# A change to a kernel

A Trainium2 kernel in Tile for eight cores. Each change is traced through the code before it is run; then its result is given, and at the end why.

## The inputs

From the reference program:

~~~python
kernel_name = 'mk_recurrent_d1_jaxref_r4_187eda'
~~~

The reference program's inputs, by name, type and shape, before any split over the cores:

~~~text
L0_attn_x: bfloat16 [2, 2048, 512]
L0_attn_norm_w: bfloat16 [512]
L0_attn_norm_b: bfloat16 [512]
L0_attn_x_proj_w: bfloat16 [256, 512]
L0_attn_dt_proj_w: bfloat16 [512, 128]
L0_attn_dt_proj_b: bfloat16 [512]
L0_attn_A_log: bfloat16 [512, 64]
L0_attn_D_param: bfloat16 [512]
L0_attn_out_proj_w: bfloat16 [512, 512]
L0_ffn_wa: bfloat16 [512, 16]
L0_ffn_rg: bfloat16 [16, 512, 256]
L0_ffn_rgb: bfloat16 [16, 256]
L0_ffn_rw1: bfloat16 [16, 512, 256]
L0_ffn_rb1: bfloat16 [16, 256]
L0_ffn_rw2: bfloat16 [16, 256, 512]
L0_ffn_rb2: bfloat16 [16, 512]
L0_ffn_sg: bfloat16 [2, 512, 256]
L0_ffn_sgb: bfloat16 [2, 256]
L0_ffn_sw1: bfloat16 [2, 512, 256]
L0_ffn_sb1: bfloat16 [2, 256]
L0_ffn_sw2: bfloat16 [2, 256, 512]
L0_ffn_sb2: bfloat16 [2, 512]
~~~

## The kernel

This version passes the check below. Parts that the changes do not touch are left out, as marked.

~~~python
import itertools
from concourse import mybir
import concourse.bass as bass
from concourse.masks import make_identity
from concourse.kernels.custom_comms.mesh import tile_mesh_allgather_device, tile_mesh_alltoall_device
F32 = mybir.dt.float32
BF = mybir.dt.bfloat16
AF = mybir.ActivationFunctionType
ALU = mybir.AluOpType
RG = [list(range(8))]
EPS = 1e-5
NT = 16
NR = 4
ND = 5
E_R, E_S = 16, 2
def input_shard_spec():
    own = ("core_b", "hbm")
    return {
        "L0_attn_dt_proj_w": (own, None),
        "L0_attn_dt_proj_b": (own,),
        "L0_attn_A_log": (own, None),
    }
def kernel(tc, ins, outs):
    nc = tc.nc
    V, A, G, T, S = nc.vector, nc.scalar, nc.gpsimd, nc.tensor, nc.sync
# ... lines 26 to 32 left out
    with tc.sbuf_pool(name="const", bufs=1) as cp, \
         tc.sbuf_pool(name="work", bufs=2) as wp, \
         tc.tile_pool(name="dram", bufs=1, space=bass.MemoryType.DRAM) as dp, \
# ... lines 36 to 38 left out
        def mtile(shape, dtype=F32):
            return psM.tile(shape, dtype, tag="m", name="m")
        xin = {}
        def front_load(i0, n):
            W = n * 128
            xt = wp.tile([128, 2, 512], BF, name="xt")
            xo = wp.tile([128, 2, 128], BF, name="xo")
# ... lines 46 to 54 left out
        xpw = wp.tile([128, 2, 512], BF, name="xpw", tag="big", bufs=1)
        S.dma_start(out=xpw[:], in_=g["attn_x_proj_w"].rearrange("(a p) d -> p a d", p=128))
        xin[0] = front_load(0, 2)
        A.preload_act_table_set("natural_log_exp_and_others")
        ident = cp.tile([128, 128], BF, name="ident")
        make_identity(nc, ident[:])
        ones = cp.tile([1, 128], BF, name="ones")
        V.memset(ones[:], 1.0)
        id3 = cp.tile([128, 192], BF, name="id3")
        V.tensor_copy(id3[:, 0:128], ident[:])
        V.tensor_tensor(id3[:, 128:192], ident[:, 0:64], ident[:, 64:128], op=ALU.add)
        nw = cp.tile([128, 4], BF, name="nw")
        nb = cp.tile([128, 4], BF, name="nb")
        dpar = cp.tile([128, 4], BF, name="dpar")
        for t_, k_ in ((nw, "attn_norm_w"), (nb, "attn_norm_b"), (dpar, "attn_D_param")):
            S.dma_start(out=t_[:], in_=g[k_].rearrange("(k p) -> p k", p=128))
        nwf = cp.tile([128, 4], F32, name="nwf")
        V.tensor_copy(nwf[:], nw[:])
        dparf = cp.tile([128, 4], F32, name="dparf")
        V.tensor_copy(dparf[:], dpar[:])
        wdr = cp.tile([128, 4, 128], BF, name="wdr")
        wB = cp.tile([128, 4, 64], BF, name="wB")
        wCd = cp.tile([128, 4, 2, 64], BF, name="wCd")
        wBd = cp.tile([128, 4, 2, 64], BF, name="wBd")
        wraw = wp.tile([128, 4, 256], BF, name="wraw", tag="xsT", bufs=1)
# ... lines 80 to 92 left out
        bdr = cp.tile([128, 1], F32, name="bdr")
        V.tensor_copy(bdr[:], psb[:, 0:1])
        bBn = cp.tile([128, 1], F32, name="bBn")
        bCn = cp.tile([128, 1], F32, name="bCn")
        bBbc = cp.tile([1, 64], BF, name="bBbc")
# ... lines 98 to 107 left out
        wown = cp.tile([128, 128], BF, name="wown")
        bown = cp.tile([128, 128], BF, name="bown")
        wob = wp.tile([128, 2, 128], BF, name="wob", bufs=1)
        dtb = cp.tile([1, 128], BF, name="dtb")
        S.dma_start(out=wob[:, 0, :], in_=g["attn_norm_w"][bass.ds(qoff, 128)].partition_broadcast(128))
        S.dma_start(out=wob[:, 1, :], in_=g["attn_norm_b"][bass.ds(qoff, 128)].partition_broadcast(128))
        def perm(t2):
            return t2.rearrange("p (h s c) -> p s h c", h=2, s=4)
        for t_, k_ in ((wown, 0), (bown, 1)):
            V.tensor_copy(t_[:].rearrange("p (s h c) -> p s h c", s=4, h=2), perm(wob[:, k_, :]))
        S.dma_start(out=dtb[:], in_=g["attn_dt_proj_b"].unsqueeze(0))
        dtw = wp.tile([128, 128], BF, name="dtw", bufs=1)
        S.dma_start(out=dtw[:], in_=g["attn_dt_proj_w"])
        dtwT = cp.tile([128, 128], BF, name="dtwT")
# ... lines 122 to 124 left out
        dtbp = cp.tile([1, 128], BF, name="dtbp")
        V.tensor_copy(dtbp[:].rearrange("p (s h c) -> p s h c", s=4, h=2), perm(dtb[:]))
        al = wp.tile([128, 64], BF, name="al", bufs=1)
        for s_ in range(4):
            S.dma_start(out=al[32 * s_:32 * s_ + 32, :], in_=g["attn_A_log"].rearrange("(h s c) n -> s h c n", h=2, s=4)[s_])
        ae = wp.tile([128, 64], BF, name="ae", bufs=1)
        A.activation(ae[:], al[:], AF.Exp)
        hm = wp.tile([128, 2, 2], F32, name="hm", bufs=1)
        for gh in range(2):
            V.tensor_reduce(hm[:, gh, :], ident[:].rearrange("p (G g h c) -> p g h G c", G=2, g=2, h=2)[:, gh], axis=mybir.AxisListType.XY, op=ALU.add)
        Ast = cp.tile([128, 2, 128], BF, name="Ast")
        for gh in range(2):
            for h in range(2):
                V.tensor_scalar(Ast[:, gh, 64 * h:64 * h + 64], ae[:], hm[:, gh, h:h + 1], -1.0, op0=ALU.mult, op1=ALU.mult)
        selq = cp.tile([64, 2, 128], BF, name="selq")
# ... lines 140 to 142 left out
        onec = cp.tile([64, 1], BF, name="onec")
        V.memset(onec[:], 1.0)
        bdD = [dp.tile([2, 64 * 4160], BF, name=f"bdD{i}") for i in range(ND)]
        XD = [dp.tile([3, 8, 17408], BF, name=f"XD{i}") for i in range(ND)]
        bcD = [dp.tile([128, 64], BF, name=f"bcD{i}") for i in range(8)]
        zt = wp.tile([128, 512], BF, name="zt", bufs=1)
        G.memset(zt[:], 0.0)
        def zero_fill(i):
            for e in range(3):
                S.dma_start(out=XD[i][e, :, 0:16384].rearrange("g (p f) -> p g f", p=32),
                            in_=zt[0:32].unsqueeze(1).to_broadcast([32, 8, 512]))
            for h in range(2):
                S.dma_start(out=bdD[i][h, 0:64 * 4096].rearrange("(p a f) -> p a f", p=64, a=8),
                            in_=zt[0:64].unsqueeze(1).to_broadcast([64, 8, 512]))
        NB = 8
        Cw = [[cp.tile([128, 64, 32], BF, name=f"Cw{i}_{o}") for o in range(2)] for i in range(1)]
        B2s = cp.tile([128, NB, 128], BF, name="B2s")
# ... lines 160 to 163 left out
        Hb = [cp.tile([128, 2 + 4096], BF, name=f"H{i}") for i in range(2)]
        p1 = cp.tile([128, 4096], BF, name="p1")
        for i in range(2):
            G.memset(Hb[i][:, 0:2], 0.0)
        carry0 = cp.tile([128, 2, 16], BF, name="carry0")
        V.memset(carry0[:], 0.0)
        def rstd(var, n, both, nm):
            v1 = wp.tile([128, n], F32, name=nm + "v1")
            V.tensor_scalar(v1[:], var, EPS, None, op0=ALU.add)
            if both:
                rv = wp.tile([128, n], F32, name=nm + "rv")
                V.reciprocal(rv[:], v1[:])
                V.tensor_tensor(rv[:], rv[:], var, op=ALU.mult)
                V.scalar_tensor_tensor(v1[:], rv[:], EPS, v1[:], op0=ALU.add, op1=ALU.mult)
            ln = wp.tile([128, n], F32, name=nm + "ln")
            A.activation(ln[:], v1[:], AF.Ln)
            r = wp.tile([128, n], F32, name=nm + "r")
            A.activation(r[:], ln[:], AF.Exp, scale=-0.5)
            return r
        fr = {}
        def front(i0, n):
            xt, xo = xin.pop(i0) if i0 in xin else front_load(i0, n)
            W = n * 128
            st = wp.tile([128, 4, 6], F32, name="st")
            mv = wp.tile([128, 4, 2], F32, name="mv")
            for j in range(n):
                V.bn_stats(st[:, j, :], xt[:, j, :])
                V.bn_aggr(mv[:, j, :], st[:, j, :])
            yield
            r = rstd(mv[:, 0:n, 1], n, True, "f")
            yield
            xs = xt
            xso = wp.tile([128, 2, 128], BF, name="xso")
            for j in range(n):
                V.tensor_scalar(xs[:, j, :], xt[:, j, :], mv[:, j, 0:1], r[:, j:j + 1], op0=ALU.subtract, op1=ALU.mult)
                V.tensor_scalar(xso[:, j, :].rearrange("p (s h c) -> p s h c", s=4, h=2), perm(xo[:, j, :]), mv[:, j, 0:1], r[:, j:j + 1], op0=ALU.subtract, op1=ALU.mult)
                yield
            xsT = wp.tile([128, 4, 256], BF, name="xsT", bufs=1)
            ps = mtile([128, 4, 256], BF)
            for j in range(n):
                for k in range(4):
                    T.transpose(ps[:, k, j * 128:(j + 1) * 128], xs[:, j, k * 128:(k + 1) * 128], ident[:])
            A.activation(xsT[:, :, 0:W], ps[:, :, 0:W], AF.Copy)
            if i0 >= 2 and i0 + n < NT:
                xin[i0 + n] = front_load(i0 + n, 2)
            yield
            ps = mtile([128, 2, 256])
            Bn = wp.tile([128, 2, 64], BF, name="Bn", bufs=3)
            drT = wp.tile([128, 256], BF, name="drT", bufs=1)
# ... lines 213 to 220 left out
            G.tensor_tensor(xso[:, 0:n, :], xso[:, 0:n, :], wown[:].unsqueeze(1).to_broadcast([128, n, 128]), op=ALU.mult)
            G.tensor_tensor(xso[:, 0:n, :], xso[:, 0:n, :], bown[:].unsqueeze(1).to_broadcast([128, n, 128]), op=ALU.add)
            ps = mtile([128, 256])
            for k in range(4):
                T.matmul(ps[:, 0:W], wCd[:, k, :, :].rearrange("p h n -> p (h n)"), xsT[:, k, 0:W], start=(k == 0), stop=(k == 3))
            Cn = wp.tile([128, 256], BF, name="Cn", bufs=3)
# ... lines 227 to 229 left out
            for j in range(n):
                for k in range(4):
                    for h in range(2):
                        T.matmul(psq[64 * h:64 * h + 64, j, :], xsT[:, k, j * 128 + 64:j * 128 + 128], wB[:, k, :], start=(k == 0), stop=False)
                for h in range(2):
                    T.matmul(psq[64 * h:64 * h + 64, j, :], ones[:, 0:64], bBbc[:], start=False, stop=True)
            b0 = i0 % NB
            for h in range(2):
# ... lines 238 to 240 left out
            for j in range(n):
                T.matmul(psz[:, j, :], drT[:, j * 128:(j + 1) * 128], dtwT[:], start=True, stop=False)
                T.matmul(psz[:, j, :], ones[:], dtbp[:], start=False, stop=True)
            rz = wp.tile([128, 2, 128], F32, name="rz", bufs=1)
            A.activation(rz[:, 0:n, :], psz[:, 0:n, :], AF.Relu)
            nz = wp.tile([128, 2, 128], F32, name="nz", bufs=1)
            A.activation(nz[:, 0:n, :], psz[:, 0:n, :], AF.Abs)
            bcp = wp.tile([64, 2, 64], BF, name="bcp", bufs=1)
# ... lines 249 to 255 left out
            qs = wp.tile([64, 2], F32, name="qs", bufs=4)
# ... lines 257 to 259 left out
            dt = wp.tile([128, 2, 128], BF, name="dt", bufs=1)
            V.tensor_tensor(dt[:, 0:n, :], rz[:, 0:n, :], nz[:, 0:n, :], op=ALU.add)
            dtx = wp.tile([128, 2, 128], BF, name="dtx", bufs=4)
# ... lines 263 to 268 left out
            dtD = wp.tile([128, 2, 256], BF, name="dtD")
# ... lines 270 to 285 left out
        def fl(t4):
            return t4[:].rearrange("p G c t -> p (G c) t")
        def mine(k):
            return fr[k // 2], 16 * (k % 2)
        def load_X(i):
            X = wp.tile([128, 3, 1024], BF, name="X", bufs=2)
            for e in range(3):
                S.dma_start(out=X[:, e, :], in_=XD[i % ND][e, :, 0:16384].rearrange("g (c f) -> g c f", c=16))
            return X
        def load(i, X=None):
            X = X or load_X(i)
            bd = wp.tile([128, 64, 64], BF, name="bd", bufs=2)
            for h in range(2):
                S.dma_start(out=bd[64 * h:64 * h + 64].rearrange("p t c -> p (t c)"), in_=bdD[i % ND][h, 0:64 * 4096].rearrange("(p f) -> p f", p=64))
            bd_t[i] = bd, X
        def pre_u1(k):
            i, gh = k // 2, k % 2
            bc = wp.tile([128, 2, 16, 64], BF, name="bc")
            src = bcD[i % 8][:].rearrange("(G r) t -> G r t", G=2)
            for h in range(2):
                r0 = 32 * gh + 16 * h
                S.dma_start(out=bc[64 * h:64 * h + 64].rearrange("p G c t -> p G (c t)"),
                            in_=src[:, r0:r0 + 16, :].rearrange("G r t -> G (r t)").partition_broadcast(64))
            hst.setdefault(k, {})["bc"] = bc
        def do_u1(k):
            qs, Bn, Cn, j, B2, dtx = fr[k // 2]
            bc = hst[k].pop("bc")
            u1 = wp.tile([128, 2, 16, 64], BF, name="u1", bufs=2)
            (V if k < 2 else G).tensor_tensor(fl(u1), fl(bc), Bn[:, j, :].unsqueeze(1).to_broadcast([128, 32, 64]), op=ALU.mult)
            hst.setdefault(k, {})["u1"] = u1
        def expo(k, e, jb):
            i, gh = k // 2, k % 2
            if jb == 0:
                hst.setdefault(k, {})[e] = wp.tile([128, 2, 16, 64], BF, name=f"E{e}", bufs=(2, 1, 2)[e])
            Eo = hst[k][e]
            X = bd_t[i][1]
            pa = psA.tile([128, 2, 512], F32, name="pa")
            for Gi in range(2):
                r0 = 64 * Gi
                T.matmul(pa[:, Gi, :], Ast[r0:r0 + 64, gh, :], X[r0:r0 + 64, e, jb * 512:(jb + 1) * 512], start=True, stop=True)
            A.activation(Eo[:, :, jb * 8:jb * 8 + 8, :].rearrange("p G c t -> p G (c t)"), pa[:], AF.Exp)
        def mmul(k):
            d = hst[k]
            V.tensor_tensor(fl(d["u1"]), fl(d[1]), fl(d["u1"]), op=ALU.mult)
            d["m"] = d["u1"]
        def mcorr(k):
            d = hst[k]
            corr = wp.tile([128, 2, 16], BF, name="corr")
            if k >= 2:
                o0 = 1 + (k % 2) * 2048
                d["cin"] = Hb[(k // 2 - 1) % 2][:, o0:o0 + 2048].rearrange("p (G c t) -> p G c t", G=2, c=16)[:, :, :, 63]
            else:
                d["cin"] = carry0[:]
            V.tensor_tensor(corr[:], d[2][:, :, :, 0], d["cin"], op=ALU.mult)
            V.memset(d[2][:, :, :, 0], 0.0)
            d["corr"] = corr
        def pvm(k, b8):
            d = hst[k]
            i, gh = k // 2, k % 2
            Gi, jb = b8 // 2, b8 % 2
            js = slice(jb * 8, jb * 8 + 8)
            cb = Gi * 32 + gh * 16 + jb * 8
            pv = psV.tile([128, 8, 64], F32, name="pv")
            T.matmul(pv[:], fr[i][4], bd_t[i][0][:, :, cb:cb + 8].rearrange("p t c -> p c t"), start=True, stop=False)
            T.matmul(pv[:].rearrange("p c t -> p (c t)"), ident[:], d["m"][:, Gi, js, :].rearrange("p c t -> p (c t)"), start=False, stop=False)
            T.matmul(pv[:, :, 0], ident[:], d["corr"][:, Gi, js], start=False, stop=True)
            d["pv", b8] = pv
        def scan(k, b8):
            d = hst[k]
            Gi, jb = b8 // 2, b8 % 2
            o0 = 1 + (k % 2) * 2048 + b8 * 512
            V.tensor_tensor_scan(Hb[k // 2 % 2][:, o0:o0 + 512],
                                 d[2][:, Gi, jb * 8:jb * 8 + 8, :].rearrange("p c t -> p (c t)"),
                                 d.pop(("pv", b8))[:].rearrange("p c t -> p (c t)"), initial=0.0, op0=ALU.mult, op1=ALU.add)
        def p1f(k):
            d = hst[k]
            H = Hb[k // 2 % 2]
            o0 = (k % 2) * 2048
            pk = p1[:, o0:o0 + 2048]
            V.tensor_tensor(pk, d[0][:].rearrange("p G c t -> p (G c t)"), H[:, o0:o0 + 2048], op=ALU.mult)
            V.tensor_tensor(pk.rearrange("p (G c t) -> p G c t", G=2, c=16)[:, :, :, 0], d[0][:, :, :, 0], d["cin"], op=ALU.mult)
            hst.pop(k)
        def ccopy(i):
            qs, Bn, Cn, j, B2, dtx = fr[i]
            for o in range(2):
                for h in range(2):
                    dst = Cw[0][o][64 * h:64 * h + 64].rearrange("p (a t) m -> p a (t m)", a=4)[:, :, h:h + 15 * 34 + 1:34]
                    G.tensor_copy(dst, Cn[64 * h:64 * h + 64, j * 128 + 64 * o:j * 128 + 64 * o + 64].rearrange("p (a b) -> p a b", a=4))
        cst = {}
        def contract(i, o):
            qs, Bn, Cn, j, B2, dtx = fr[i]
            rd = i // 4
            if o:
                if i % 4 == 0:
                    ysb_t[rd] = wp.tile([128, 8, 64], BF, name="ysb", bufs=4)
                Sq = wp.tile([64, 2, 128], BF, name="Sq")
                V.tensor_scalar(Sq[:], selq[:], qs[:, j:j + 1], None, op0=ALU.mult)
                cst[i] = Sq, mtile([128, 2, 64])
            Sq, py = cst[i]
            def at(base, t):
                return base.rearrange("p (gh G c t) -> p G gh c t", gh=2, G=2, c=16)[:, :, :, :, t]
            src = Hb[i % 2][:, 1:4097] if o else p1[:]
            if not o:
                for h in range(2):
                    T.matmul(py[:, 0, :], Sq[:, h, :], dtx[0:64, j, :].rearrange("p (s h c) -> p h s c", s=4, h=2)[:, h],
                             start=(h == 0), stop=False, skip_group_check=True)
            for b in range(16):
                for a in range(4):
                    t = a * 16 + b
                    T.matmul(py[32 * a:32 * a + 32, o, :], Cw[0][o][:, t, :], at(src, t),
                             start=(b == 0 and o == 1), stop=(b == 15), skip_group_check=True)
            if not o:
                A.activation(ysb_t[rd][:, 2 * (i % 4):2 * (i % 4) + 2, :], py[:], AF.Copy)
                cst.pop(i)
                if i + 1 < NT:
                    ccopy(i + 1)
        LAST = 2 * NT - 1
        def cycle(k):
            ct = k > 0 and k % 2 == 0
            i = k // 2 - 1
            nx, nx2 = k < LAST, k + 2 <= LAST
            if nx2:
                pre_u1(k + 2)
            if nx:
                expo(k + 1, 2, 0)
            scan(k, 0)
            fs()
            pvm(k, 2)
            if nx:
                expo(k + 1, 2, 1)
            scan(k, 1)
            if ct:
                contract(i, 1)
            pvm(k, 3)
            bs()
            if nx:
                expo(k + 1, 0, 0)
                mmul(k + 1)
            if nx2:
                do_u1(k + 2)
            fs()
            if nx:
                expo(k + 1, 0, 1)
            scan(k, 2)
            if ct:
                contract(i, 0)
            if nx:
                mcorr(k + 1)
            bs()
            if nx2:
                expo(k + 2, 1, 0)
            if k % 2 and (k + 3) // 2 < NT:
                load((k + 3) // 2)
            if nx:
                pvm(k + 1, 0)
            scan(k, 3)
            fs()
            if nx2:
                expo(k + 2, 1, 1)
            if nx:
                pvm(k + 1, 1)
            bs()
            p1f(k)
            fs()
            bs()
        xown = cp.tile([128, 4, 512], BF, name="xown")
        xn1 = cp.tile([128, 4, 512], BF, name="xn1")
        xn1T = cp.tile([128, 4, 512], BF, name="xn1T")
        gt = cp.tile([128, 4, 512], BF, name="gt")
        def ffn():
            for rd in range(NR):
                for bb in range(2):
                    S.dma_start(out=xown[64 * bb:64 * bb + 64, rd, :],
                                in_=xf[bass.DynSlice(bb * 2048 + rd * 512 + (pid // 2) * 128 + pid % 2, 64, 2), :])
# ... lines 460 to 462 left out
            st = wp.tile([128, 4, 6], F32, name="st")
            mv = wp.tile([128, 4, 2], F32, name="mv")
            for j in range(4):
                V.bn_stats(st[:, j, :], xown[:, j, :])
                V.bn_aggr(mv[:, j, :], st[:, j, :])
            r = rstd(mv[:, :, 1], 4, False, "o")
            for j in range(4):
                V.tensor_scalar(xn1[:, j, :], xown[:, j, :], mv[:, j, 0:1], r[:, j:j + 1], op0=ALU.subtract, op1=ALU.mult)
                ps = mtile([128, 4, 128], BF)
                for k in range(4):
# ... lines 473 to 475 left out
            for ee in range(0, 16, 4):
                zero_rows(0, 128, (ee,))
                yield
            wa = wp.tile([128, 4, 16], BF, name="wa", bufs=1)
            S.dma_start(out=wa[:], in_=g["ffn_wa"].rearrange("(k p) e -> p k e", p=128))
            psl = mtile([128, 4, 16])
            for j in range(4):
                for k in range(4):
                    T.matmul(psl[:, j, :], xn1T[:, k, j * 128:(j + 1) * 128], wa[:, k, :], start=(k == 0), stop=(k == 3))
            aff = wp.tile([128, 4, 16], F32, name="aff", bufs=1)
            A.activation(aff[:], psl[:], AF.Exp, scale=-1.0)
            V.tensor_scalar(aff[:], aff[:], 1.0, None, op0=ALU.add)
            V.reciprocal(aff[:], aff[:])
            yield
            comb = wp.tile([128, 4, 18], BF, name="comb", bufs=1)
            V.memset(comb[:], 1.0)
            oh = wp.tile([128, 2, 4, 16], BF, name="oh", bufs=1)
            ohs = wp.tile([128, 4, 16], BF, name="ohs", bufs=1)
            for j in range(4):
                m8 = wp.tile([128, 8], F32, name="m8")
                V.max(m8[:], aff[:, j, :])
                ssum = wp.tile([128, 1], F32, name="ssum")
                V.tensor_tensor(ssum[:], m8[:, 0:1], m8[:, 1:2], op=ALU.add)
                V.reciprocal(ssum[:], ssum[:])
                V.tensor_scalar(c12[:, j, :], m8[:, 0:2], ssum[:, 0:1], None, op0=ALU.mult)
                i8 = wp.tile([128, 8], mybir.dt.uint32, name="i8")
                V.max_index(i8[:], m8[:], aff[:, j, :])
                i8f = wp.tile([128, 2], F32, name="i8f")
                V.tensor_copy(i8f[:], i8[:, 0:2])
                for o in range(2):
                    V.tensor_scalar(oh[:, o, j, :], iot[:], i8f[:, o:o + 1], None, op0=ALU.is_equal)
                V.tensor_scalar(comb[:, j, 0:16], oh[:, 0, j, :], c12[:, j, 0:1], None, op0=ALU.mult)
                V.scalar_tensor_tensor(comb[:, j, 0:16], oh[:, 1, j, :], c12[:, j, 1:2], comb[:, j, 0:16], op0=ALU.mult, op1=ALU.add)
                if j % 2:
                    yield
            V.tensor_tensor(ohs[:], oh[:, 0], oh[:, 1], op=ALU.add)
            yield
            psp = mtile([128, 5, 16])
            for j in range(4):
                for jj in range(j + 1):
                    T.matmul(psp[:, j, :], (tri if jj == j else ones128)[:], ohs[:, jj, :], start=(jj == 0), stop=(jj == j))
            for jj in range(4):
                T.matmul(psp[:, 4, :], ones128[:], ohs[:, jj, :], start=(jj == 0), stop=(jj == 3))
            base = wp.tile([128, 5, 16], F32, name="base", bufs=1)
            V.tensor_copy(base[:], psp[:])
            V.tensor_tensor(base[:, 0:4, :], base[:, 0:4, :], iot512[:].unsqueeze(1).to_broadcast([128, 4, 16]), op=ALU.add)
            yield
            dstf = wp.tile([128, 2, 4], F32, name="dstf", bufs=1)
            for o in range(2):
                sel = wp.tile([128, 4, 16], F32, name="sel")
                V.tensor_tensor(sel[:], oh[:, o], base[:, 0:4, :], op=ALU.mult)
                V.tensor_reduce(dstf[:, o, :], sel[:], axis=mybir.AxisListType.X, op=ALU.add)
            V.tensor_copy(dsti[:], dstf[:])
            cntf = wp.tile([128, 1], F32, name="cntf", bufs=1)
# ... lines 530 to 537 left out
            gbr = wp.tile([36, 128], BF, name="gbr", bufs=1)
            b1r = wp.tile([36, 128], BF, name="b1r", bufs=1)
            for t_, dst, rn, sn in ((gbr, gbt, "ffn_rgb", "ffn_sgb"), (b1r, b1t, "ffn_rb1", "ffn_sb1")):
                S.dma_start(out=t_[0:32, :], in_=g[rn].rearrange("e (a f) -> (e a) f", a=2))
                S.dma_start(out=t_[32:36, :], in_=g[sn].rearrange("e (a f) -> (e a) f", a=2))
                ps = mtile([128, 36], BF)
                T.transpose(ps[:], t_[:], ident[0:36, 0:36])
                A.activation(dst[:].rearrange("p e a -> p (e a)"), ps[:], AF.Copy)
            S.dma_start(out=b2[0:16, :], in_=g["ffn_rb2"])
            S.dma_start(out=b2[16:18, :], in_=g["ffn_sb2"])
            for j in range(4):
                yield
                scatter(j)
            yield
        CAP = 512
        def scatter(j):
            for o in range(2):
                G.indirect_dma_start(out=Xd[:, :], out_offset=bass.IndirectOffsetOnAxis(ap=dsti[:, o, j:j + 1], axis=0),
                                     in_=xn1[:, j, :], in_offset=None)
        def zero_rows(lo, n, ees=(0, 4, 8, 12)):
            for ee in ees:
                S.dma_start(out=Xd[ee * CAP:(ee + 4) * CAP, :].rearrange("(e r) d -> r e d", e=4)[lo:lo + n],
                            in_=zt[:].unsqueeze(1).to_broadcast([128, 4, 512]))
        Xd = dp.tile([16 * CAP, 512], BF, name="Xd")
        Od = dp.tile([16 * CAP, 512], BF, name="Od")
        iot = cp.tile([128, 16], F32, name="iot")
        G.iota(iot[:], pattern=[[1, 16]], base=0, channel_multiplier=0, allow_small_or_imprecise_dtypes=True)
        iot512 = cp.tile([128, 16], F32, name="iot512")
        G.iota(iot512[:], pattern=[[CAP, 16]], base=0, channel_multiplier=0, allow_small_or_imprecise_dtypes=True)
        ones128 = cp.tile([128, 128], BF, name="ones128")
        V.memset(ones128[:], 1.0)
        tri = cp.tile([128, 128], BF, name="tri")
        G.affine_select(out=tri[:], in_=ones128[:], pattern=[[1, 128]], compare_op=ALU.is_gt, fill=0.0, base=0, channel_multiplier=-1)
        c12 = cp.tile([128, 4, 2], F32, name="c12")
        dsti = cp.tile([128, 2, 4], mybir.dt.uint32, name="dsti")
        cnti = cp.tile([128, 1], mybir.dt.uint32, name="cnti")
        combT = cp.tile([18, 512], BF, name="combT")
        gbt = cp.tile([128, 18, 2], F32, name="gbt")
        b1t = cp.tile([128, 18, 2], F32, name="b1t")
        b2 = cp.tile([18, 512], BF, name="b2")
        acc = cp.tile([128, 4, 512], F32, name="acc")
        def wload(e):
            rg, r1, ee = (g["ffn_rg"], g["ffn_rw1"], e) if e < 16 else (g["ffn_sg"], g["ffn_sw1"], e - 16)
            wg = wp.tile([128, 4, 256], BF, name="wg")
            w1 = wp.tile([128, 4, 256], BF, name="w1")
            S.dma_start(out=wg[:], in_=rg[ee].rearrange("(k p) f -> p k f", p=128))
            S.dma_start(out=w1[:], in_=r1[ee].rearrange("(k p) f -> p k f", p=128))
            return wg, w1
        def w2load(e, tag="w2"):
            r2, ee = (g["ffn_rw2"], e) if e < 16 else (g["ffn_sw2"], e - 16)
            w2 = wp.tile([128, 2, 512], BF, name="w2", tag=tag, bufs=3 if tag == "w2" else 2)
            S.dma_start(out=w2[:], in_=r2[ee].rearrange("(a p) d -> p a d", p=128))
            return w2
        def xload(e, ch):
            xe = wp.tile([128, 512], BF, name="xe")
            S.dma_start(out=xe[:], in_=Xd[e * CAP + ch * 128:e * CAP + ch * 128 + 128, :])
            return xe
        def pre_routed(e, ws, xe, gp, hp):
            xeT = wp.tile([128, 4, 128], BF, name="xeT")
            ps = mtile([128, 4, 128], BF)
            for k in range(4):
                T.transpose(ps[:, k, :], xe[:, k * 128:(k + 1) * 128], ident[:])
            A.activation(xeT[:], ps[:], AF.Copy)
            yield
            pg = mtile([128, 4, 128])
            for w in range(2):
                for a in range(2):
                    for k in range(4):
                        T.matmul(pg[:, 2 * w + a, :], ws[w][:, k, a * 128:(a + 1) * 128], xeT[:, k, :], start=(k == 0), stop=(k == 3))
            for w, b_, d_ in ((0, gbt, gp), (1, b1t, hp)):
                for a in range(2):
                    A.activation(d_[:, a, :], pg[:, 2 * w + a, :], AF.Identity, bias=b_[:, e, a:a + 1])
            yield
        def pre_shared(e, ws, gp, hp):
            for w_, b_, d_ in ((ws[0], gbt, gp), (ws[1], b1t, hp)):
                for a in range(2):
                    pg = mtile([128, 512])
                    for k in range(4):
                        T.matmul(pg[:], w_[:, k, a * 128:(a + 1) * 128], xn1T[:, k, :], start=(k == 0), stop=(k == 3))
                    A.activation(d_[:, a, :], pg[:], AF.Identity, bias=b_[:, e, a:a + 1])
                    yield
        def out_routed(e, ch, y, w2):
            po = mtile([128, 512])
            for a in range(2):
                T.matmul(po[:], y[:, a, :], w2[:, a, :], start=(a == 0), stop=(a == 1))
            ob = wp.tile([128, 512], BF, name="ob")
            A.activation(ob[:], po[:], AF.Copy)
            S.dma_start(out=Od[e * CAP + ch * 128:e * CAP + ch * 128 + 128, :], in_=ob[:])
            yield
        def moe():
            ws = wload(16)
            for ph in range(2):
                es = [16, 17, 0, 1, 2, 3] if ph == 0 else list(range(4, 16))
                yh = wp.tile([128, 2, 3072], BF, name="yh", tag="big", bufs=1)
                view = {}
                off = 0
                for e in es:
                    n = 1024 if e >= 16 else 256
                    view[e] = [yh[:, q, off:off + n].rearrange("p (a t) -> p a t", a=2) for q in range(2)]
                    off += n
                xe = xe1 if ph else None
                for n_, e in enumerate(es):
                    nxt = es[n_ + 1] if n_ + 1 < len(es) else (4 if ph == 0 else None)
                    wn = wload(nxt) if nxt is not None else None
                    xn = xload(nxt, 0) if nxt is not None and nxt < 16 and n_ + 1 < len(es) else None
                    if e >= 16:
                        yield from pre_shared(e, ws, *view[e])
                    else:
                        yield from pre_routed(e, ws, xe, *view[e])
                    ws, xe = wn, xn
                A.activation(yh[:, 0, :], yh[:, 0, :], AF.Gelu)
                if ph == 1:
                    overflow()
                A.preload_act_table_set("natural_log_exp_and_others")
                tags = ["w2", "w2", "w2", "wg", "w1", "w2"] if ph == 0 else ["w2", "w2", "w2", "wg", "w1", "wg", "w1"] * 2
                ahead = len(tags) - 1 if ph == 0 else 7
                w2q = [w2load(e, t_) for e, t_ in zip(es[:ahead], tags)]
                w2s = []
                for _ in range(3):
                    yield
                ym = iter(es)
                def ymult():
                    e = next(ym, None)
                    if e is not None:
                        V.tensor_tensor(view[e][0], view[e][0], view[e][1], op=ALU.mult)
                ymult()
                yield
                for n_, e in enumerate(es):
                    gp = view[e][0]
                    ymult()
                    w2 = w2q.pop(0)
                    if e >= 16:
                        w2s.append(w2)
                        if e == 17:
                            yield
                            for j in range(4):
                                for hf in range(2):
                                    cs = slice(hf * 256, hf * 256 + 256)
                                    ts = slice(j * 128, j * 128 + 128)
                                    po = mtile([128, 256])
                                    T.matmul(po[:], ident[:], xn1[:, j, cs], start=True, stop=False)
                                    T.matmul(po[:], combT[:, ts], b2[:, cs], start=False, stop=False)
                                    for q in range(2):
                                        for a in range(2):
                                            T.matmul(po[:], view[16 + q][0][:, a, ts], w2s[q][:, a, cs], start=False, stop=(q == 1 and a == 1))
                                    A.activation(acc[:, j, cs], po[:], AF.Copy)
                                    yield
                    else:
                        yield from out_routed(e, 0, gp, w2)
                    if ph == 0:
                        if n_ == 1:
                            w2q.append(w2load(es[5], tags[5]))
                    elif n_ + ahead < len(es):
                        w2q.append(w2load(es[n_ + ahead], tags[n_ + ahead]))
                xe1 = xload(4, 0) if ph == 0 else None
        def overflow():
            cnt = nc.values_load(cnti[0:1, 0:1], min_val=0, max_val=512)
            with tc.If(cnt > 128):
                for ch in range(1, CAP // 128):
                    zero_rows(ch * 128, 128)
                for j in range(4):
                    scatter(j)
                for ch in range(1, CAP // 128):
                    for e in range(16):
                        yo = wp.tile([128, 2, 2, 128], BF, name="yo", bufs=1)
                        for _ in pre_routed(e, wload(e), xload(e, ch), yo[:, 0], yo[:, 1]):
                            pass
                        A.activation(yo[:, 0], yo[:, 0], AF.Gelu)
                        V.tensor_tensor(yo[:, 0], yo[:, 0], yo[:, 1], op=ALU.mult)
                        for _ in out_routed(e, ch, yo[:, 0], w2load(e)):
                            pass
        def ffn_gate():
            gts = []
            def gather(j):
                gs = []
                for o in range(2):
                    gg = wp.tile([128, 512], BF, name=f"gg{o}", tag=("wg", "w1")[o])
                    G.indirect_dma_start(out=gg[:], out_offset=None, in_=Od[:, :],
                                         in_offset=bass.IndirectOffsetOnAxis(ap=dsti[:, o, j:j + 1], axis=0))
                    gs.append(gg)
                gts.append(gs)
            for _ in range(6):
                yield
            gather(0)
            yield
            gather(1)
            for _ in range(5):
                yield
            for j in range(4):
                for o in range(2):
                    V.scalar_tensor_tensor(acc[:, j, :], gts[j][o][:], c12[:, j, o:o + 1], acc[:, j, :], op0=ALU.mult, op1=ALU.add)
                yield
                ex = wp.tile([128, 512], F32, name="ex", bufs=1)
                A.activation(ex[:], acc[:, j, :], AF.Exp, scale=-1.0)
                A.activation(ex[:], ex[:], AF.Ln, bias=1.0)
                A.activation(ex[:], ex[:], AF.Exp, scale=-1.0)
                if j + 2 < 4:
                    gather(j + 2)
                yield
                V.tensor_tensor(gt[:, j, :], acc[:, j, :], ex[:], op=ALU.mult)
                yield
        WoTp = cp.tile([128, 4, 512], BF, name="WoTp")
        WoTD = cp.tile([128, 4, 512], BF, name="WoTD")
        def prep_out():
            wo = wp.tile([128, 4, 512], BF, name="wo", tag="big", bufs=1)
            S.dma_start(out=wo[:], in_=g["attn_out_proj_w"].rearrange("(a p) d -> p a d", p=128))
            for k in range(4):
                ps = mtile([128, 4, 128], BF)
                for a in range(4):
                    T.transpose(ps[:, a, :], wo[:, a, k * 128:(k + 1) * 128], ident[:])
                V.tensor_scalar(WoTD[:, k, :], ps[:].rearrange("p a o -> p (a o)"), dparf[:, k:k + 1], None, op0=ALU.mult)
                yield
            for qp in range(2):
                for h in range(2):
                    ps = mtile([128, 4, 128], BF)
                    for a in range(4):
                        for q2 in range(2):
                            d0 = (2 * qp + q2) * 128 + h * 64
                            T.transpose(ps[64 * q2:64 * q2 + 64, a, :], wo[:, a, d0:d0 + 64], ident[:])
                    V.tensor_copy(WoTp[:, qp * 2 + h, :], ps[:].rearrange("p a o -> p (a o)"))
                    yield
        def xd_part(rd, po):
            for k in range(4):
                T.matmul(po[:], xn1T[:, k, rd * 128:(rd + 1) * 128], WoTD[:, k, :], start=(k == 0), stop=False, skip_group_check=True)
            return po
        def finish(rd):
            ys = ysb_t.pop(rd)
            yr = wp.tile([128, 8, 64], BF, name="yr", bufs=1)
            tile_mesh_alltoall_device(tc, yr[:], ys[:], replica_groups=RG)
            for _ in range(8):
                yield
            if rd == NR - 1:
                po = xd_part(rd, psV.tile([128, 512], F32, name="po", tag="pv"))
            yT = wp.tile([128, 4, 128], BF, name="yT")
# ... lines 772 to 778 left out
            for bb in range(2):
                for qp in range(2):
                    for h in range(2):
                        lhs = yT[:, bb * 2 + qp, :].rearrange("p (t h) -> p h t", h=2)[:, h, :]
                        T.matmul(po[64 * bb:64 * bb + 64, :], lhs, WoTp[:, qp * 2 + h, :], start=False, stop=(qp == 1 and h == 1), skip_group_check=True)
            yield
            sg = wp.tile([128, 512], F32, name="sg", tag="ex", bufs=1)
            V.tensor_tensor(sg[:], po[:], gt[:, rd, :], op=ALU.mult)
            res = wp.tile([128, 512], BF, name="res", bufs=1)
            V.tensor_tensor(res[:], sg[:], xown[:, rd, :], op=ALU.add)
            allr = wp.tile([128, 8, 512], BF, name="allr", tag="big", bufs=1)
            tile_mesh_allgather_device(tc, allr[:], res[:], "R p f -> S p R f", replica_groups=RG)
# ... lines 791 to 794 left out
                S.dma_start(out=out[bb, rd * 512:(rd + 1) * 512, :].rearrange("(tt t o) d -> t tt o d", t=64, o=2),
                            in_=allr[64 * bb:64 * bb + 64].rearrange("p (tt o) d -> p tt o d", o=2))
        def back():
            yield from ffn()
            yield from prep_out()
            yield from moe()
            yield from ffn_gate()
            for rd in range(NR):
                while done[0] < 8 * rd + 8:
                    yield
                yield from finish(rd)
        def fronts():
            for i0 in range(4, NT, 2):
                if i0 < ND:
                    for i in range(i0, min(i0 + 2, ND)):
                        zero_fill(i)
                yield from front(i0, 2)
                while done[0] < 2 * i0 - 8:
                    waiting[0] = True
                    yield
                waiting[0] = False
            waiting[0] = True
            while True:
                yield
        done = [-1]
        waiting = [False]
        fq, bq = fronts(), back()
        def fs():
            next(fq)
            if waiting[0]:
                next(bq, None)
        def bs():
            next(bq, None)
        def need(i):
            while i < NT and i not in fr:
                next(fq)
        f0 = front(0, 2)
        next(f0)
        xin[2] = front_load(2, 2)
        zero_fill(0)
        zero_fill(1)
        while 0 not in fr:
            next(f0)
        X0 = load_X(0)
        pre_u1(0)
        for _ in f0:
# ... lines 841 to 848 left out
        f1 = front(2, 2)
        fq = itertools.chain(f1, fq)
        with tc.manual_schedule(engines={mybir.EngineType.PE, mybir.EngineType.Activation, mybir.EngineType.DVE, mybir.EngineType.SP, mybir.EngineType.Pool}):
            for k, e in ((0, 1), (0, 2), (0, 0), (1, 1)):
                for jb in range(2):
                    expo(k, e, jb)
                    next(fq)
                if e == 2:
                    mmul(0)
                    mcorr(0)
            ccopy(0)
# ... lines 860 to 872 left out
~~~

## The check

Each version is built for the chip and then run in the instruction-level simulator with its race detector on. The run must end, and the outputs must be finite and agree with the reference within bounds. A version can fail by a data race, a semaphore race, a deadlock, NaN or inf, wrong values, a read of memory that it has not written, or a refusal by the build. The simulator fills memory that was never written with NaN and refuses most reads of bytes that still belong to an earlier tile. Tile gives a tile its slot at its first write; tiles of one tag take their slots in the order in which the code first writes them, while other ready work may be reordered; a deadlock over slots is found when the kernel is built.

## Change 1, to the kernel above

~~~diff
--- before.py
+++ after.py
@@ -175,6 +175,7 @@
                 V.reciprocal(rv[:], v1[:])
                 V.tensor_tensor(rv[:], rv[:], var, op=ALU.mult)
                 V.scalar_tensor_tensor(v1[:], rv[:], EPS, v1[:], op0=ALU.add, op1=ALU.mult)
+            yield
             ln = wp.tile([128, n], F32, name=nm + "ln")
             A.activation(ln[:], v1[:], AF.Ln)
             r = wp.tile([128, n], F32, name=nm + "r")
@@ -190,14 +191,14 @@
                 V.bn_stats(st[:, j, :], xt[:, j, :])
                 V.bn_aggr(mv[:, j, :], st[:, j, :])
             yield
-            r = rstd(mv[:, 0:n, 1], n, True, "f")
+            r = yield from rstd(mv[:, 0:n, 1], n, True, "f")
             yield
             xs = xt
             xso = wp.tile([128, 2, 128], BF, name="xso")
             for j in range(n):
                 V.tensor_scalar(xs[:, j, :], xt[:, j, :], mv[:, j, 0:1], r[:, j:j + 1], op0=ALU.subtract, op1=ALU.mult)
                 V.tensor_scalar(xso[:, j, :].rearrange("p (s h c) -> p s h c", s=4, h=2), perm(xo[:, j, :]), mv[:, j, 0:1], r[:, j:j + 1], op0=ALU.subtract, op1=ALU.mult)
-                yield
+            yield
             xsT = wp.tile([128, 4, 256], BF, name="xsT", bufs=1)
             ps = mtile([128, 4, 256], BF)
             for j in range(n):
@@ -407,33 +408,31 @@
             if nx2:
                 pre_u1(k + 2)
             if nx:
-                expo(k + 1, 2, 0)
+                expo(k + 1, 2, 1)
             scan(k, 0)
             fs()
             pvm(k, 2)
             if nx:
-                expo(k + 1, 2, 1)
+                expo(k + 1, 0, 0)
             scan(k, 1)
             if ct:
                 contract(i, 1)
             pvm(k, 3)
             bs()
             if nx:
-                expo(k + 1, 0, 0)
+                expo(k + 1, 0, 1)
                 mmul(k + 1)
             if nx2:
                 do_u1(k + 2)
             fs()
-            if nx:
-                expo(k + 1, 0, 1)
+            if nx2:
+                expo(k + 2, 1, 0)
             scan(k, 2)
             if ct:
                 contract(i, 0)
             if nx:
                 mcorr(k + 1)
             bs()
-            if nx2:
-                expo(k + 2, 1, 0)
             if k % 2 and (k + 3) // 2 < NT:
                 load((k + 3) // 2)
             if nx:
@@ -446,6 +445,8 @@
                 pvm(k + 1, 1)
             bs()
             p1f(k)
+            if nx2:
+                expo(k + 2, 2, 0)
             fs()
             bs()
         xown = cp.tile([128, 4, 512], BF, name="xown")
@@ -453,6 +454,8 @@
         xn1T = cp.tile([128, 4, 512], BF, name="xn1T")
         gt = cp.tile([128, 4, 512], BF, name="gt")
         def ffn():
+            wa = wp.tile([128, 4, 16], BF, name="wa", bufs=1)
+            S.dma_start(out=wa[:], in_=g["ffn_wa"].rearrange("(k p) e -> p k e", p=128))
             for rd in range(NR):
                 for bb in range(2):
                     S.dma_start(out=xown[64 * bb:64 * bb + 64, rd, :],
@@ -465,7 +468,7 @@
             for j in range(4):
                 V.bn_stats(st[:, j, :], xown[:, j, :])
                 V.bn_aggr(mv[:, j, :], st[:, j, :])
-            r = rstd(mv[:, :, 1], 4, False, "o")
+            r = yield from rstd(mv[:, :, 1], 4, False, "o")
             for j in range(4):
                 V.tensor_scalar(xn1[:, j, :], xown[:, j, :], mv[:, j, 0:1], r[:, j:j + 1], op0=ALU.subtract, op1=ALU.mult)
                 ps = mtile([128, 4, 128], BF)
@@ -476,14 +479,14 @@
             for ee in range(0, 16, 4):
                 zero_rows(0, 128, (ee,))
                 yield
-            wa = wp.tile([128, 4, 16], BF, name="wa", bufs=1)
-            S.dma_start(out=wa[:], in_=g["ffn_wa"].rearrange("(k p) e -> p k e", p=128))
             psl = mtile([128, 4, 16])
             for j in range(4):
                 for k in range(4):
                     T.matmul(psl[:, j, :], xn1T[:, k, j * 128:(j + 1) * 128], wa[:, k, :], start=(k == 0), stop=(k == 3))
             aff = wp.tile([128, 4, 16], F32, name="aff", bufs=1)
             A.activation(aff[:], psl[:], AF.Exp, scale=-1.0)
+            yield
+            yield
             V.tensor_scalar(aff[:], aff[:], 1.0, None, op0=ALU.add)
             V.reciprocal(aff[:], aff[:])
             yield
@@ -506,8 +509,7 @@
                     V.tensor_scalar(oh[:, o, j, :], iot[:], i8f[:, o:o + 1], None, op0=ALU.is_equal)
                 V.tensor_scalar(comb[:, j, 0:16], oh[:, 0, j, :], c12[:, j, 0:1], None, op0=ALU.mult)
                 V.scalar_tensor_tensor(comb[:, j, 0:16], oh[:, 1, j, :], c12[:, j, 1:2], comb[:, j, 0:16], op0=ALU.mult, op1=ALU.add)
-                if j % 2:
-                    yield
+                yield
             V.tensor_tensor(ohs[:], oh[:, 0], oh[:, 1], op=ALU.add)
             yield
             psp = mtile([128, 5, 16])
@@ -546,12 +548,14 @@
             S.dma_start(out=b2[0:16, :], in_=g["ffn_rb2"])
             S.dma_start(out=b2[16:18, :], in_=g["ffn_sb2"])
             for j in range(4):
-                yield
-                scatter(j)
-            yield
+                for o in range(2):
+                    yield
+                    scatter(j, (o,))
+            for _ in range(4):
+                yield
         CAP = 512
-        def scatter(j):
-            for o in range(2):
+        def scatter(j, os=(0, 1)):
+            for o in os:
                 G.indirect_dma_start(out=Xd[:, :], out_offset=bass.IndirectOffsetOnAxis(ap=dsti[:, o, j:j + 1], axis=0),
                                      in_=xn1[:, j, :], in_offset=None)
         def zero_rows(lo, n, ees=(0, 4, 8, 12)):
@@ -589,7 +593,7 @@
             S.dma_start(out=w2[:], in_=r2[ee].rearrange("(a p) d -> p a d", p=128))
             return w2
         def xload(e, ch):
-            xe = wp.tile([128, 512], BF, name="xe")
+            xe = wp.tile([128, 512], BF, name="xe", tag=("xe", "ob")[e % 2], bufs=2)
             S.dma_start(out=xe[:], in_=Xd[e * CAP + ch * 128:e * CAP + ch * 128 + 128, :])
             return xe
         def pre_routed(e, ws, xe, gp, hp):
@@ -626,6 +630,7 @@
             yield
         def moe():
             ws = wload(16)
+            xs_done = {4}
             for ph in range(2):
                 es = [16, 17, 0, 1, 2, 3] if ph == 0 else list(range(4, 16))
                 yh = wp.tile([128, 2, 3072], BF, name="yh", tag="big", bufs=1)
@@ -635,16 +640,19 @@
                     n = 1024 if e >= 16 else 256
                     view[e] = [yh[:, q, off:off + n].rearrange("p (a t) -> p a t", a=2) for q in range(2)]
                     off += n
-                xe = xe1 if ph else None
+                xq = xe1 if ph else []
                 for n_, e in enumerate(es):
                     nxt = es[n_ + 1] if n_ + 1 < len(es) else (4 if ph == 0 else None)
+                    for e2 in es[n_ + 1:n_ + 3]:
+                        if e2 < 16 and e2 not in xs_done:
+                            xs_done.add(e2)
+                            xq.append(xload(e2, 0))
                     wn = wload(nxt) if nxt is not None else None
-                    xn = xload(nxt, 0) if nxt is not None and nxt < 16 and n_ + 1 < len(es) else None
                     if e >= 16:
                         yield from pre_shared(e, ws, *view[e])
                     else:
-                        yield from pre_routed(e, ws, xe, *view[e])
-                    ws, xe = wn, xn
+                        yield from pre_routed(e, ws, xq.pop(0), *view[e])
+                    ws = wn
                 A.activation(yh[:, 0, :], yh[:, 0, :], AF.Gelu)
                 if ph == 1:
                     overflow()
@@ -689,7 +697,7 @@
                             w2q.append(w2load(es[5], tags[5]))
                     elif n_ + ahead < len(es):
                         w2q.append(w2load(es[n_ + ahead], tags[n_ + ahead]))
-                xe1 = xload(4, 0) if ph == 0 else None
+                xe1 = [xload(4, 0)] if ph == 0 else None
         def overflow():
             cnt = nc.values_load(cnti[0:1, 0:1], min_val=0, max_val=512)
             with tc.If(cnt > 128):
@@ -708,21 +716,21 @@
                             pass
         def ffn_gate():
             gts = []
-            def gather(j):
+            free = iter([("wg", 2), ("wg", 2), ("w1", 2), ("w1", 2), ("w2", 3), ("w2", 3), ("w2", 3), ("xe", 2)])
+            for _ in range(6):
+                yield
+            for j in range(4):
                 gs = []
                 for o in range(2):
-                    gg = wp.tile([128, 512], BF, name=f"gg{o}", tag=("wg", "w1")[o])
+                    t_, n_ = next(free)
+                    gg = wp.tile([128, 512], BF, name="gg", tag=t_, bufs=n_)
                     G.indirect_dma_start(out=gg[:], out_offset=None, in_=Od[:, :],
                                          in_offset=bass.IndirectOffsetOnAxis(ap=dsti[:, o, j:j + 1], axis=0))
                     gs.append(gg)
+                    yield
                 gts.append(gs)
-            for _ in range(6):
-                yield
-            gather(0)
-            yield
-            gather(1)
-            for _ in range(5):
-                yield
+            yield
+            yield
             for j in range(4):
                 for o in range(2):
                     V.scalar_tensor_tensor(acc[:, j, :], gts[j][o][:], c12[:, j, o:o + 1], acc[:, j, :], op0=ALU.mult, op1=ALU.add)
@@ -731,16 +739,12 @@
                 A.activation(ex[:], acc[:, j, :], AF.Exp, scale=-1.0)
                 A.activation(ex[:], ex[:], AF.Ln, bias=1.0)
                 A.activation(ex[:], ex[:], AF.Exp, scale=-1.0)
-                if j + 2 < 4:
-                    gather(j + 2)
                 yield
                 V.tensor_tensor(gt[:, j, :], acc[:, j, :], ex[:], op=ALU.mult)
                 yield
         WoTp = cp.tile([128, 4, 512], BF, name="WoTp")
         WoTD = cp.tile([128, 4, 512], BF, name="WoTD")
-        def prep_out():
-            wo = wp.tile([128, 4, 512], BF, name="wo", tag="big", bufs=1)
-            S.dma_start(out=wo[:], in_=g["attn_out_proj_w"].rearrange("(a p) d -> p a d", p=128))
+        def prep_out(wo):
             for k in range(4):
                 ps = mtile([128, 4, 128], BF)
                 for a in range(4):
@@ -764,7 +768,7 @@
             ys = ysb_t.pop(rd)
             yr = wp.tile([128, 8, 64], BF, name="yr", bufs=1)
             tile_mesh_alltoall_device(tc, yr[:], ys[:], replica_groups=RG)
-            for _ in range(8):
+            for _ in range(12):
                 yield
             if rd == NR - 1:
                 po = xd_part(rd, psV.tile([128, 512], F32, name="po", tag="pv"))
@@ -795,8 +799,10 @@
                 S.dma_start(out=out[bb, rd * 512:(rd + 1) * 512, :].rearrange("(tt t o) d -> t tt o d", t=64, o=2),
                             in_=allr[64 * bb:64 * bb + 64].rearrange("p (tt o) d -> p tt o d", o=2))
         def back():
+            wo = wp.tile([128, 4, 512], BF, name="wo", tag="big", bufs=1)
+            S.dma_start(out=wo[:], in_=g["attn_out_proj_w"].rearrange("(a p) d -> p a d", p=128))
             yield from ffn()
-            yield from prep_out()
+            yield from prep_out(wo)
             yield from moe()
             yield from ffn_gate()
             for rd in range(NR):
@@ -849,11 +855,11 @@
         f1 = front(2, 2)
         fq = itertools.chain(f1, fq)
         with tc.manual_schedule(engines={mybir.EngineType.PE, mybir.EngineType.Activation, mybir.EngineType.DVE, mybir.EngineType.SP, mybir.EngineType.Pool}):
-            for k, e in ((0, 1), (0, 2), (0, 0), (1, 1)):
-                for jb in range(2):
+            for k, e in ((0, 1), (0, 2), (0, 0), (1, 1), (1, 2)):
+                for jb in range(1 if k and e == 2 else 2):
                     expo(k, e, jb)
                     next(fq)
-                if e == 2:
+                if (k, e) == (0, 2):
                     mmul(0)
                     mcorr(0)
             ccopy(0)
~~~

### Trace

1. The hunks in order.
- `rstd` gains a `yield` and becomes a generator (tags fv1, frv, fln, fr, ov1, oln, or).
- `front` uses `yield from` and merges two loop yields into one.
- `cycle`: the expo calls move one place earlier. This touches E0 (2 slots), E1 (1), E2 (2) and the PSUM tag pa.
- `ffn`: wa is hoisted, and yields are added around aff, comb and the scatters. `scatter` gains `os`.
- `xload`: tag xe or ob by parity.
- `moe`: xe is prefetched two experts ahead through `xq`.
- `ffn_gate`: eight gathers go to tags wg, w1, w2 and xe.
- `wo` moves to the start of `back` (tag big, 1 slot).
- `finish` waits 12 yields.
- The prologue adds `expo(1, 2, 0)` and one `next(fq)`.

2. Is every `rstd` caller converted? The printed callers are `front` and `ffn`, and both now read `r = yield from rstd(...)`, so `r` is the returned tile. In `front` the yields up to xsT were stats, rstd and two in the loop, four in all. They are now stats, inside rstd, after rstd and after the loop, again four. The step at which Bn, Cn and dtx are first written within a front does not move.

3. `st` and `mv` are shared by `front` and `ffn`, two slots each. Can the longer hold in `ffn` block? `ffn` holds mv from bn_aggr until the j=3 `tensor_scalar`; the added yield lengthens that by one back step. A cycle calls `fs()` four times and `bs()` four times, and a front allocates one mv over many steps. A deadlock would need two front mv tiles to be held at once inside the few back steps of that hold, with the earlier one not released before the later one's first write. Lines 473-475 are left out, so the exact length is unknown, but a front alone takes more than five steps. One extra step does not make room for two fronts.

4. E2 by hand. Prologue: `range(1 if k and e == 2 else 2)` gives (0,2) both halves and (1,2) only jb=0. Thus E2[0] and E2[1] take the two slots. Cycle 0 starts with `expo(1, 2, 1)`, whose `hst[1][2]` exists. It ends with `expo(2, 2, 0)`, which needs a third E2 tile. The holder E2[0] is read by mcorr(0), scan(0,0) to scan(0,3), the last of them before `p1f(0)`, which does not read `d[2]`. All readers stand earlier in the code, so the ACT write waits for DVE only on earlier work. Middle trip k=9: jb=1 of E2[10] first, jb=0 of E2[11] last; E2[9] is done. Last trips, LAST=31: cycle 29 issues `expo(31, 2, 0)`, cycle 30 has nx2 false but issues `expo(31, 2, 1)`, and cycle 31 issues none. Every half is written once.

5. Does mcorr or scan see a half that is not written? `mcorr(k + 1)` follows `expo(k + 1, 2, 1)` in cycle k, and jb=0 came at the end of cycle k-1. The memset of column 0 therefore comes after both exponentials, which is what keeps the zeros. Closed by that order.

6. E1 has one slot. `expo(k + 2, 1, 0)` now stands before scan(k,2) but after `mmul(k + 1)`, the only reader of E1[k+1]. Its second half stays after scan(k,3), before the next cycle's mmul. E0: both halves of E0[k+1] are emitted before `p1f(k + 1)`; E0[k] holds the other slot until p1f(k). In the prologue, `(k, e) == (0, 2)` runs mmul(0) once, before (1,1) takes E1.

7. X for the earlier exponentials: `expo(k + 2, ...)` uses bd_t[(k+2)//2]. For k=2 that is i=2, loaded in cycle 1 by `load((k + 3) // 2)`; for k=3 it is i=2 as well. Cycle 0 needs i=1, which the version before also used in cycle 0 through `expo(k + 2, 1, 0)`; its load is in left-out lines. The X slot taken by load(3) in cycle 3 was X[1], last read by `expo(3, 0, 1)` in cycle 2.

8. The extra `next(fq)` advances the fronts one step. Could Bn or Cn (3 slots) then be requested before release? front(6) cannot start until done reaches 0, so at earliest at cycle 1's first fs. Its Bn is written at the sixth step, in cycle 2, after do_u1(3) in cycle 1. Cn comes in that step or later, and the seventh step is past cycle 2's contract(0,0), whose `ccopy(1)` is the last Cn[front 0] read. Front steps are left out in part; but f1 and front(4) together need far more steps than the prologue's nine, so front(6) really starts later. This does not fail on what is printed.

9. `wo` early in tag big: the earlier holder is xpw, read during setup (partly left out), before `back` starts. The next printed big user is yh in `moe`, after `prep_out(wo)` has read it all. wa keeps its own tag, and its DMA precedes its matmuls.

10. psM tiles: does an added yield keep one alive? After `A.activation(aff...)` psl is already read; at the rstd yields no mtile is open. The comb and scatter yields hold none. py between contract(i,1) and contract(i,0) meets no new long-lived partner.

11. `xq` by hand. ph 0: at e=16 xload(0) takes xe; e=17, xload(1) takes ob; e=0, xload(2) takes xe's second slot and pops 0; e=1, xload(3) takes ob's second and pops 1; e=2 and 3 pop 2 and 3. Then out_routed's ob tiles reuse slots whose transposes come earlier. At the end `xe1 = [xload(4, 0)]`. ph 1: e=4 loads 5 (ob) and 6 (xe, beside xe4) and pops 4; e=5 loads 7 beside 5; e=6 loads 8 into the slot of 4, already read. e=14 and 15 load nothing new. Order of pops equals order of appends; `xs_done` stops a double load. In `overflow` each xe is consumed before the next two of its parity.

12. Scatters: `scatter(j, (o,))` for o=0,1 covers the old pair; the overflow call keeps the default. Xd reads after them are tracked through the DRAM tile, so xload waits for completion.

13. Gathers: all eight are live before the first use. Tags give wg 2 of 2, w1 2 of 2, w2 3 of 3, xe 1 of 2, so none waits for another gather. Former holders are ph 1's w2 tiles and an earlier xe tile, all read inside `moe`. gg is 1024 bytes in slots of at least that size. Od rows are written by the stores before; the Trainium skill's DMA page says completion must be waited for, and Od is a tracked tile.

14. More back steps delay `finish`; ysb has four slots for four rounds, so none is reused. The final drain is left out.

15. No fault found. The riskiest new access is the ACT write of E2[k+2] at the end of cycle k, closed by `scan(k, 3)` standing before it as the last reader of E2[k]. What remains is slot timing in left-out front and finish lines. The forecast is a pass.

Verdict before the run: it passes the check (chance of passing: 84 in 100).

### Result

The version passed the check.

## Why change 1 passed

A near version deadlocked:

~~~text
concourse.bass_interp.DeadlockException: Deadlock detected!
Tile E1_571 (needed by I-575, InstActivation from kernel.py::327) is waiting for a slot of tag 'E1' (without tag= or offset=, a tile's tag is its name) of pool 'work' (bufs=1); all of that tag's slots are held by E1_489.
Tile pa_613 (needed by I-614, InstMatmult from kernel.py::326) is waiting for a slot of tag 'pa' (without tag= or offset=, a tile's tag is its name) of pool 'psA' (bufs=2); all of that tag's slots are held by pa_572, pa_585.
[cut]
~~~

From that version to this one:

~~~diff
--- before.py
+++ after.py
@@ -860,5 +860,5 @@
                     expo(k, e, jb)
                     next(fq)
-                if e == 2:
+                if (k, e) == (0, 2):
                     mmul(0)
                     mcorr(0)
~~~

The easiest place to break was the prologue. The change appends (1, 2) to its list so that E2 of k=1 is half built before cycle 0. A guard on `e == 2` alone would then fire twice. `if (k, e) == (0, 2):` runs `mmul(0)` and `mcorr(0)` once, between (0, 2) and (1, 1).

E1 has one slot (`bufs=(2, 1, 2)[e]`), and `mmul` reads `d[1]`. In the near version a second `mmul(0)` stands after (1, 1) and (1, 2). E1 of k=0 therefore keeps a reader later in the code than the first write of E1 of k=1. The message fits: E1_571, wanted by I-575, waits for E1_489. With that activation stuck, pa_572 and pa_585 stay held, and I-614 waits for pa_613, likely the matmul of `expo(1, 2, 0)`, which precedes the second `mmul(0)` in the code. What keeps that DVE read from running first is cut off; likely it is DVE work of the `next(fq)` steps, which needs the stalled engines.

The rule comes from code and message: a tag with one slot needs the old tile's last reader ahead of the new tile's first write, where the fixed order of `manual_schedule` otherwise keeps that reader behind work that waits for that write. In the cycles `mmul(k + 1)` stands before `expo(k + 2, 1, 0)`. The deadlock was found at build, so nothing reached a chip; the passing version on a chip was not run.

The trace in hindsight. The forecast was right. Step 6 decided it: it names E1's single slot, `mmul` as its only reader, and the tuple guard running `mmul(0)` "once, before (1,1) takes E1", exactly the line the near version lacks. Step 15 ranked E2 as riskiest instead, though the near failure lay in E1. Step 4's halves, step 8's nine prologue steps and step 11's slots recount correctly. Steps 3, 7, 8 and 14 rested partly on left-out lines; step 8's start of front(6) was an estimate. The pass settles those slot-order doubts for this build.

To carry over. When an entry is added to a loop whose body holds a guarded action, check whether the guard now fires again, and whether the repeat reads a tile of a one-slot tag after its successor's first write.
